# A change to a kernel

A Trainium2 kernel in raw Bass. Each change is traced through the code before it is run; then its result is given, and at the end why.

## The inputs

From the reference program:

~~~python
kernel_name = 'mk_lm_tower_d1_tok_ids1024_r4_716155'
~~~

The reference program's inputs, by name, type and shape:

~~~text
x: int32 [16, 128]
mask_BS_i1_0: int32 [16, 128]
L0_tok_word_emb: float32 [30522, 256]
L0_tok_pos_emb: float32 [128, 256]
L0_tok_type_emb: float32 [2, 256]
L0_tok_gamma: float32 [256]
L0_tok_beta: float32 [256]
L0_attn_Wk: float32 [256, 256]
L0_attn_Wq: float32 [256, 256]
L0_attn_Wv: float32 [256, 256]
L0_attn_Wo: float32 [256, 256]
L0_attn_bo: float32 [256]
L0_attn_kln_w: float32 [16]
L0_attn_kln_b: float32 [16]
L0_attn_qln_w: float32 [16]
L0_attn_qln_b: float32 [16]
L0_ffn_gate_w: float32 [8, 256]
L0_ffn_expert_bias: float32 [8]
L0_ffn_w1: float32 [8, 256, 704]
L0_ffn_w2: float32 [8, 704, 256]
L0_ffn_w3: float32 [8, 256, 704]
~~~

## The kernel

This version passes the check below. Parts that the changes do not touch are left out, as marked.

~~~python
from contextlib import ExitStack
import concourse.bass as bass
import concourse.mybir as mybir
P = 128
B = 16
D = 256
DK = D // P
H = 16
HD = D // H
HP = 32
HB = DK
RG = P // HP
GROUPS = H // RG
E = 8
# ... lines 15 to 25 left out
WARM_START, WARM_FIRST, WARM_EXPERTS = 32, 14, 12
QK_BANK, VY_BANK, T_BANK, O_BANK = 4, 5, 6, 7
GATE_AT = 320
MAGIC = float(0x5F3759DF)
BATCH = ((0, 8), (8, 12), (12, 15), (15, 16))
def spread(ap, axis, count):
    ap = ap.unsqueeze(axis)
    shape = list(ap.shape)
    shape[axis] = count
    return ap.broadcast_to(shape)
def build_tower(nc, ids, types, word, rows, w_qkv, w_o, head_cols, gate_t, w1, w3, w2, out):
    f32, bf16, f16 = mybir.dt.float32, mybir.dt.bfloat16, mybir.dt.float16
    i32, u32 = mybir.dt.int32, mybir.dt.uint32
    ALU, ACT, AX = mybir.AluOpType, mybir.ActivationFunctionType, mybir.AxisListType
    x2_dram = nc.dram_tensor("x2_rows", (TOK, XW), f32).ap()
    ctx = ExitStack()
    with ctx:
        def sb(name, shape, dt=f32):
            return ctx.enter_context(nc.sbuf_tensor(name, shape, dt))
        def sem(name):
            return ctx.enter_context(nc.semaphore(name))
# ... lines 47 to 50 left out
        wo_sb = sb("wo_sb", [P, DK, D])
# ... lines 52 to 59 left out
        identb = sb("identb", [P, P], bf16)
        upper = sb("upper", [P, P], bf16)
        onesb = sb("onesb", [P, P], bf16)
        mask = sb("mask", [P, P], bf16)
# ... lines 64 to 66 left out
        mv = sb("mv", [P, 3, 2])
        eps = sb("eps", [P, 3])
        veps = sb("veps", [P, 3])
        rstd = sb("rstd", [P, 3])
        neghalf = sb("neghalf", [P, 1])
        v_late = sb("v_late", [P, H * HP])
        ss = sb("ss", [P, 2 * H])
        sse = sb("sse", [P, 2 * H])
        guess = sb("guess", [P, 2 * H], i32)
        nwt = sb("nwt", [P, 2, 2 * H])
        rqk = sb("rqk", [P, 2 * H])
# ... lines 78 to 80 left out
        oT = sb("oT", [P, DK, P])
        x2 = [sb(f"x2_{p}", [P, D]) for p in range(2)]
        x2T = sb("x2T", [P, DK, P])
        logits = sb("logits", [P, B, E])
# ... lines 85 to 113 left out
        PS = ctx.enter_context(nc.psum_tensor("PS", [P, 8, 512], f32))
        h_all = arena[:, 0:B * D].rearrange("p (b d) -> p b d", d=D)
        qkn = arena[:, B * D:B * D + 2 * D]
        o_raw = arena[:, B * D + 2 * D:B * D + 2 * D + H * HP]
        rden = sb("rden", [P, H])
# ... lines 119 to 122 left out
        aT = [front[:, p * D:(p + 1) * D].rearrange("p (k s) -> p k s", k=DK) for p in range(2)]
        a_n, x_base, tmp, o_n = (front[:, at:at + D] for at in (512, 768, 1024, 1792))
# ... lines 125 to 130 left out
        sq = late[:, 3 * D:5 * D]
        x_in = [x_pair[:, p * D:(p + 1) * D] for p in range(2)]
# ... lines 133 to 135 left out
        gamma, beta, bo = rows_sb[:, 3, :], rows_sb[:, 4, :], rows_sb[:, 5, :]
        probs, probsT = work[0], work[1]
# ... lines 138 to 144 left out
        ranks = PS[:, QK_BANK, 0:(B + 1) * E].rearrange("p (b e) -> p b e", e=E)
# ... lines 146 to 162 left out
        pool_chain, dve_chain = sem("pool_chain"), sem("dve_chain")
        x_base_ready, x_summed, pool_bo = sem("x_base_ready"), sem("x_summed"), sem("pool_bo")
        var_e, var_a, var_f, var_qk = sem("var_e"), sem("var_a"), sem("var_f"), sem("var_qk")
        rstd_e, rstd_a, rstd_f, rstd_qk = sem("rstd_e"), sem("rstd_a"), sem("rstd_f"), sem("rstd_qk")
        x_used, a_ready = sem("x_used"), sem("a_ready")
        aT_ps, aT_ready, qk_done, v_done, v_ready, sq_ready = (
            sem("aT_ps"), sem("aT_ready"), sem("qk_done"), sem("v_done"), sem("v_ready"), sem("sq_ready"))
        qkn_ready, qk_ps, qk_ready = sem("qkn_ready"), sem("qk_ps"), sem("qk_ready")
        s_done, max_done, exp_done = sem("s_done"), sem("max_done"), sem("exp_done")
        probsT_ps, probsT_ready, pv_done, o_ready = (
            sem("probsT_ps"), sem("probsT_ready"), sem("pv_done"), sem("o_ready"))
        o_raw_ready, o_back, oT_ps, oT_ready, wo_done = (
            sem("o_raw_ready"), sem("o_back"), sem("oT_ps"), sem("oT_ready"), sem("wo_done"))
        x2_ready, x2T_ps, x2T_ready = sem("x2_ready"), sem("x2T_ps"), sem("x2T_ready")
        x2_stored = [sem(f"x2_stored{p}") for p in range(2)]
        gate_done, logits_read = sem("gate_done"), sem("logits_read")
        gmax_ready, gexp_ready, score_ready = sem("gmax_ready"), sem("gexp_ready"), sem("score_ready")
        chosen_ready, rank_done, lanes_ready, picked = (
            sem("chosen_ready"), sem("rank_done"), sem("lanes_ready"), sem("picked"))
# ... lines 182 to 192 left out
        def wait(eng, s, n):
            if isinstance(n, int):
                n = min(n, B)
                if n <= 0:
                    return
            eng.wait_ge(s, n)
        def chain(eng, s):
            k = [0]
            def link(ins):
                k[0] += 1
                ins.then_inc(s, 1)
                eng.wait_ge(s, k[0])
# ... lines 205 to 209 left out
        def valid(t):
            return not isinstance(t, int) or 0 <= t < B
# ... lines 212 to 219 left out
        def at_step(t, n):
            return isinstance(t, int) and t == n
# ... lines 222 to 228 left out
        def _(sp):
# ... lines 230 to 232 left out
            sp.dma_start(rows_sb[:, 1:3, :],
                         spread(rows[P:P + 2, :], 0, P)).then_inc(ld_first, 16)
            sp.dma_start(rows_sb[:, 3:6, :],
                         spread(rows[P + 2:P + 5, :], 0, P)).then_inc(ld_small, 16)
            sp.dma_start(ebias[:, :], spread(rows[P + 5, 0:E], 0, P)).then_inc(ld_small, 16)
# ... lines 238 to 254 left out
            def step(t, p, half):
                u = t - 2
                if at_step(t, B):
                    sp.wait_ge(v_done, B)
                    sp.wait_ge(var_qk, B)
                    sp.wait_ge(s_done, RG * B)
                    load_expert(E - 1)
                if valid(u):
                    sp.wait_ge(x2_ready, u + 1)
                    sp.dma_start(x2_dram[bass.ds(u * P, P), 0:D], x2[p][:, :]).then_inc(x2_stored[p], 16)
                    sp.dma_start(out[bass.ds(u * P, P), :],
                                 h_all[:, bass.ds(u, 1), :].rearrange("p o d -> p (o d)")).then_inc(h_stored, 16)
# ... lines 267 to 276 left out
        def _(pool):
# ... lines 278 to 287 left out
            def constants_1():
# ... lines 289 to 291 left out
                g.tensor_copy(identb[:, :], ident[:, :]).then_inc(pool_const, 1)
# ... lines 293 to 313 left out
            def gather(u, q, link):
                wait(pool, x_used, u - 1)
                link(g.tensor_copy(idx[q][:, :], ids_sb[:, bass.ds(u, 1)]))
                g.indirect_dma_start(x_in[q][:, :], None, word,
                                     bass.IndirectOffsetOnAxis(idx[q][:, :], 0)).then_inc(gathered[q], 16)
            def power(c, done, link):
                link(g.tensor_tensor(veps[:, c:c + 1], mv[:, c, 1:2], eps[:, c:c + 1], ALU.add))
                g.tensor_tensor(rstd[:, c:c + 1], veps[:, c:c + 1], neghalf[:, :], ALU.pow).then_inc(done, 1)
            def qk_power(u, link):
                pool.wait_ge(var_qk, u + 1)
                y0, a, b = guess[:, :].bitcast(f32), nwt[:, 0, :], nwt[:, 1, :]
                link(g.tensor_tensor(a, y0, y0, ALU.mult))
                link(g.tensor_tensor(a, a, sse[:, :], ALU.mult))
                link(g.tensor_scalar(b, a, 0.375, -1.25, ALU.mult, ALU.add))
                link(g.tensor_tensor(b, b, a, ALU.mult))
                link(g.tensor_scalar(b, b, 1.875, None, ALU.add))
                link(g.tensor_tensor(b, b, y0, ALU.mult))
                link(g.tensor_tensor(a, b, b, ALU.mult))
                link(g.tensor_tensor(a, a, sse[:, :], ALU.mult))
                link(g.tensor_scalar(a, a, -0.5, 1.5, ALU.mult, ALU.add))
                g.tensor_tensor(rqk[:, :], a, b, ALU.mult).then_inc(rstd_qk, 1)
            def step(t, p, half):
                link, clear = chain(pool, pool_chain)
                u = t - 2
# ... lines 338 to 346 stand in the diff
                    if at_step(t, -AHEAD):
                        constants_1()
                        pool.wait_ge(prep_done, 1)
                u = t + 4
# ... lines 351 to 356 stand in the diff
                    hu = h_all[:, bass.ds(u, 1), :].rearrange("p o d -> p (o d)")
                    g.tensor_tensor(hu, hu, bo, ALU.add).then_inc(pool_bo, 1)
                u = t + 5
                if valid(u):
                    wait(pool, x_summed, u)
# ... lines 362 to 371 stand in the diff
                    constants_3()
                clear()
            attention(pool, step)
            pool.wait_ge(rstd_f, B)
            pool.wait_ge(pv_done, B)
            g.memset(w2_sb[FT:P, :, FK - 1, :], 0.0).then_inc(pads_ready, 1)
            for p in range(2):
                g.memset(hT_sb[p][FT:P, FK - 1, :], 0.0).then_inc(pads_ready, 1)
            pool.wait_ge(pads_ready, 3)
            pool.wait_ge(src_ready, 1)
            for p in range(2):
                pool.wait_ge(x2_stored[p], 16 * B // 2)
            pool.wait_ge(score_stored, 16 * len(BATCH))
            pool.wait_ge(table_done, 1)
            def gather_tile(t, p, link):
                link(g.tensor_copy(src_c[p][:, :], src_i[:, bass.ds(t, 1)]))
                g.indirect_dma_start(xg_sb[p], None, x2_dram,
                                     bass.IndirectOffsetOnAxis(src_c[p][:, :], 0)).then_inc(xg_loaded[p], 16)
            def scatter(t, p, link):
                pool.wait_ge(y_ready, t + 1)
                link(g.tensor_copy(dst_c[p][:, :], dest_i[:, bass.ds(t, 1)]))
                g.indirect_dma_start(out, bass.IndirectOffsetOnAxis(dst_c[p][:, :], 0), y_sb[p][:, :],
                                     None, compute_op=ALU.add).then_inc(y_stored[p], 16)
# ... lines 395 to 421 left out
        def _(act):
# ... lines 423 to 425 left out
            act.dma_start(wo_sb[:, :, :], w_o.rearrange("(k p) n -> p k n", p=P)).then_inc(ld_rest, 16)
            act.dma_start(gate_sb[:, :, :], gate_t.rearrange("(k p) n -> p k n", p=P)).then_inc(ld_rest, 16)
            def gate_exponentials(b):
                s0, s1 = BATCH[b]
                act.wait_ge(gmax_ready, b + 1)
                a.activation(score[:, s0:s1, :], score[:, s0:s1, :], ACT.Exp).then_inc(gexp_ready, 1)
            def step(t, p, half):
                def exponentials(r):
                    act.wait_ge(max_done, RG * t + r + 1)
                    for g in range(GROUPS):
                        c = r * GROUPS + g
                        last = a.activation(probs[:, c * P:(c + 1) * P], PS[:, r, g * P:(g + 1) * P], ACT.Exp,
                                            bias=nmax[:, c:c + 1])
                    last.then_inc(exp_done, 1)
# ... lines 440 to 446 stand in the diff
                    a.activation(x2T[:, :, :].rearrange("p k s -> p (k s)"), PS[:, T_BANK, 0:D],
                                 ACT.Copy).then_inc(x2T_ready, 1)
                def values_out(u):
                    act.wait_ge(v_done, u + 1)
                    wait(act, pv_done, u - 1)
                    a.activation(v_aug[1 - p][:, :, 0:HD], PS[:, VY_BANK, 0:D].rearrange("p (h s) -> p h s", s=HD),
                                 ACT.Copy).then_inc(v_ready, 1)
                def outputs_out(u):
                    act.wait_ge(pv_done, u + 1)
                    wait(act, o_back, u)
                    a.activation(o_raw, PS[:, O_BANK, :], ACT.Copy).then_inc(o_raw_ready, 1)
                def normalized_out(u):
                    act.wait_ge(oT_ps, u + 1)
                    wait(act, wo_done, u)
                    a.activation(oT[:, :, :].rearrange("p k s -> p (k s)"), PS[:, O_BANK, 0:D],
                                 ACT.Copy).then_inc(oT_ready, 1)
                def queries_and_keys_out(u):
                    act.wait_ge(qk_ps, u + 1)
                    if not isinstance(u, int) or u > 0:
                        act.wait_ge(s_done, RG * u)
                    for dst, at, c in ((qT[0], 0, 0), (qT[1], 0, 2), (kT, D, 4)):
                        last = a.activation(dst.rearrange("p b s -> p (b s)"), PS[:, T_BANK, at:at + D],
                                            ACT.Identity, scale=cols_sb[:, c:c + 1], bias=cols_sb[:, c + 1:c + 2])
                    last.then_inc(qk_ready, 1)
                def squares(u):
# ... lines 472 to 508 stand in the diff
                    gate_exponentials(1)
                if at_step(t, B):
                    gate_exponentials(2)
                if at_step(t, B + 1):
                    gate_exponentials(3)
            act.wait_ge(pool_const, 2)
            a.activation(gmax[:, 0:1], ident[:, 0:1], ACT.Exp)
            act.wait_ge(ld_small, 48)
            act.wait_ge(spare_init, 16)
            act.wait_ge(prep_done, 2)
            attention(act, step)
            def weights_in(t, p):
                e = act.value_load(er_i[0:1, bass.ds(t, 1)], min_val=0, max_val=E - 1)
                if not isinstance(t, int) or t >= 2:
                    act.wait_ge(w13_done, t - 1)
                a.activation(ws[p][:, 0:1, :], w13_sb[:, bass.ds(e, 1), 0, :], ACT.Copy).then_inc(w_a_ready, 1)
            def x_out(t, p):
                act.wait_ge(xT_tr, t + 1)
                a.activation(xT_sb[p].rearrange("p k s -> p (k s)"), PS[:, T_BANK, 0:D], ACT.Copy).then_inc(xT_ready, 1)
            def silu(t, p):
                act.wait_ge(w13_done, t + 1)
                if not isinstance(t, int) or t >= 2:
# ... lines 531 to 545 left out
        def _(dve):
# ... lines 547 to 555 left out
            v.tensor_tensor(type_diff, type_diff, rows_sb[:, 1, :], ALU.subtract).then_inc(prep_done, 1)
            def scale_queries():
                v.tensor_scalar(cols_sb[:, 0:4], cols_sb[:, 0:4], HD ** -0.5, None,
                                ALU.mult).then_inc(prep_done, 1)
            def center_weights():
                dve.wait_ge(ld_qkv, 16)
                for kk in range(DK):
# ... lines 563 to 566 left out
                    v.tensor_tensor(wqk, wqk, spread(mean, 2, HD),
                                    ALU.add).then_inc(prep_done, 1)
            def stats(link, src, c, var):
                link(v.bn_stats(st6[:, c, :], src))
                v.bn_aggr(mv[:, c, :], st6[:, c, :]).then_inc(var, 1)
            def normalize(dst, src, c):
                return v.tensor_scalar(dst, src, mv[:, c, 0:1], rstd[:, c:c + 1], ALU.subtract, ALU.mult)
            def row(u):
                return h_all[:, bass.ds(u, 1), :].rearrange("p o d -> p (o d)")
            def gate_shift(b, link):
                s0, s1 = BATCH[b]
                dve.wait_ge(logits_read, s1)
                link(v.tensor_reduce(gmax[:, s0:s1], logits[:, s0:s1, :], axis=AX.X, op=ALU.max))
                v.tensor_tensor(score[:, s0:s1, :], logits[:, s0:s1, :], spread(gmax[:, s0:s1], 2, E),
                                ALU.subtract).then_inc(gmax_ready, 1)
            def gate_scores(b, link):
# ... lines 583 to 586 left out
                v.tensor_tensor(score[:, s0:s1, :], score[:, s0:s1, :], spread(grs[:, s0:s1], 2, E),
                                ALU.mult).then_inc(score_ready, 1)
# ... lines 589 to 591 left out
            def best_two(s0, s1, link):
                for s in range(s0, s1):
                    last = v.max(top8[:, s, :], biased[:, s, :])
                link(last)
                for s in range(s0, s1):
                    last = v.max_index(topi[:, s, :], top8[:, s, :], biased[:, s, :])
                link(last)
            def choose(b, link):
                s0, s1 = BATCH[b]
                link(v.tensor_copy(topf[:, :, s0:s1], topi[:, s0:s1, 0:TOPK].rearrange("p b c -> p c b")))
                shape = [P, TOPK, s1 - s0, E]
                link(v.tensor_tensor(oneh[:, :, s0:s1, :],
                                     iota_e[:, :].unsqueeze(1).unsqueeze(1).broadcast_to(shape),
                                     topf[:, :, s0:s1].unsqueeze(3).broadcast_to(shape), ALU.is_equal))
                v.tensor_tensor(chosen[:, s0:s1, :], oneh[:, 0, s0:s1, :], oneh[:, 1, s0:s1, :],
                                ALU.add).then_inc(chosen_ready, 1)
            def picked_ranks(source, s0, s1, link):
                picks[0] += 1
                v.tensor_tensor(ranked[:, :, s0:s1, :], oneh[:, :, s0:s1, :],
                                spread(source[:, s0:s1, :], 1, TOPK), ALU.mult).then_inc(picked, 1)
                dve.wait_ge(picked, picks[0])
                link(v.tensor_reduce(rank[:, :, s0:s1], ranked[:, :, s0:s1, :], axis=AX.X, op=ALU.add))
                link(v.tensor_copy(rank_i[:, :, s0:s1], rank[:, :, s0:s1]))
            def lane_rows(b, link):
                s0, s1 = BATCH[b]
                link(v.tensor_scalar(lane_i[:, :, s0:s1], rank_i[:, :, s0:s1], P - 1, None, ALU.bitwise_and))
                link(v.tensor_copy(lane[:, :, s0:s1], lane_i[:, :, s0:s1]))
                for c in range(TOPK):
                    last = v.tensor_tensor(lanes[:, c, s0:s1, :], spread(iota_lane[:, :], 1, s1 - s0),
                                           spread(lane[:, c, s0:s1], 2, P), ALU.is_equal)
                last.then_inc(lanes_ready, 1)
            def step(t, p, half):
                link, clear = chain(dve, dve_chain)
                def maxima(r):
                    dve.wait_ge(s_done, RG * t + r + 1)
                    v.tensor_reduce(nmax[:, RG * r:RG * r + RG], PS[:, r, :].rearrange("p (g s) -> p g s", s=P),
                                    axis=AX.X, op=ALU.max, negate=True).then_inc(max_done, 1)
# ... lines 629 to 673 stand in the diff
                    dve.wait_ge(x_base_ready, u + 1)
                    dve.wait_ge(gathered[p], 16 * (half(4) + 1))
                    v.tensor_tensor(x, x, x_base, ALU.add).then_inc(x_summed, 1)
                    dve.wait_ge(x_summed, u + 1)
                    stats(link, x, 0, var_e)
# ... lines 679 to 687 stand in the diff
                    wait(dve, aT_ps, u)
# ... lines 689 to 697 stand in the diff
                if at_step(t, B - 5):
                    gate_shift(0, link)
                if at_step(t, B - 4):
                    gate_scores(0, link)
                    best_two(0, 4, link)
                if at_step(t, B - 3):
                    best_two(4, 8, link)
                    choose(0, link)
                    gate_shift(1, link)
                if at_step(t, B - 2):
                    gate_scores(1, link)
                    best_two(*BATCH[1], link)
                    choose(1, link)
                if at_step(t, B - 1):
                    dve.wait_ge(rank_done, 1)
                    dve.wait_ge(qk_ps, B)
                    dve.wait_ge(pv_done, B - 1)
                    picked_ranks(ranks, *BATCH[0], link)
                    lane_rows(0, link)
                if at_step(t, B):
# ... lines 718 to 733 stand in the diff
            k[0] = 0
            def link(ins):
                k[0] += 1
                ins.then_inc(route_step, 1)
                dve.wait_ge(route_step, k[0])
            gate_shift(3, link)
            dve.wait_ge(rank_done, 3)
            picked_ranks(ranks, *BATCH[2], link)
            gate_scores(3, link)
            best_two(*BATCH[3], link)
            choose(3, link)
            dve.wait_ge(oT_ps, B)
            lane_rows(2, link)
            dve.wait_ge(rank_done, 4)
            link(v.tensor_tensor(over[:, :, :], spread(counts, 2, RB), spread(steps16[:, :], 1, E), ALU.is_gt))
            link(v.tensor_reduce(ntile[:, :], over[:, :, :], axis=AX.X, op=ALU.add))
            link(v.tensor_tensor(prior[:, :, :], below[:, :, :], spread(ntile[:, :], 1, E), ALU.mult))
            v.tensor_reduce(base[:, :], prior[:, :, :], axis=AX.X, op=ALU.add).then_inc(base_ready, 1)
            dve.wait_ge(base_ready, 1)
            link(v.tensor_tensor(based[:, :, :], ranks[:, 0:B, :], spread(base[:, :], 1, B), ALU.add))
            picked_ranks(based, 0, B, link)
# ... lines 755 to 757 left out
            for c in range(TOPK):
                link(v.tensor_tensor(eq[:, c, :, :], spread(iota_tile[:, :], 1, B), spread(tile_at[:, c, :], 2, NTP),
                                     ALU.is_equal))
                v.tensor_tensor(eq_id[:, c, :, :], eq[:, c, :, :], spread(token[:, :], 2, NTP),
                                ALU.mult).then_inc(eq_ready, 1)
# ... lines 763 to 765 left out
            v.tensor_scalar(er_i[:, :], er[:, :], -1.0, None, ALU.add).then_inc(er_ready, 1)
            dve.wait_ge(table_done, 1)
            v.tensor_scalar(src_i[:, :], table, -1.0, 0.0, ALU.add, ALU.max).then_inc(src_ready, 1)
            link(v.tensor_scalar(empty[:, :], table, 0.5, spare[:, :], ALU.is_lt, ALU.mult))
            v.scalar_tensor_tensor(dest_i[:, :], table, -1.0, empty[:, :], ALU.add, ALU.add).then_inc(dest_ready, 1)
            def weights_in(t, p):
# ... lines 772 to 774 left out
                v.tensor_copy(ws[p][:, 1:2, :], w13_sb[:, bass.ds(e, 1), 1, :]).then_inc(w_v_ready, 1)
                return e
            def scale(t, p, n, e):
                dve.wait_ge(xg_loaded[p], 16 * n)
                v.tensor_scalar(xg_sb[p][:, 0:D], xg_sb[p][:, 0:D], xg_sb[p][:, bass.ds(e + D, 1)], None,
                                ALU.mult).then_inc(xs_ready, 1)
            def times(t, p):
# ... lines 782 to 785 left out
                v.tensor_tensor(hT_sb[p][0:FT, FK - 1, :], s_sb[p][0:FT, FK - 1, :], up_ps[p][FT:P, FK - 1, 0, :],
                                ALU.mult).then_inc(hh_ready, 1)
            def y_out(t, p, stored):
# ... lines 789 to 791 left out
                v.tensor_copy(y_sb[p][:, :], PS[:, 7, 0:D]).then_inc(y_ready, 1)
# ... lines 793 to 808 left out
        def _(pe):
            n = nc.tensor
            def transposes(src, count, bank, at=0):
                for i in range(count):
                    last = n.transpose(PS[:, bank, at + i * P:at + (i + 1) * P], src[:, i * P:(i + 1) * P],
                                       ident[:, :])
                return last
            def keep_warm(count):
                for _ in range(count):
                    n.matmul(PS[:, 0, :], identb[:, :], spread(identb[:, :], 1, GROUPS), start=True, stop=True)
            def head_column(h):
                return h % 8 // 2 * GROUPS + h // 8 * 2 + h % 2
            def rank(b):
                s0, s1 = BATCH[b]
                pe.wait_ge(chosen_ready, b + 1)
                if b == 0:
                    pe.wait_ge(qkn_ready, B)
                else:
                    pe.wait_ge(picked, b)
                n.matmul(ranks[:, s0:s1, :], upper[:, :], chosen[:, s0:s1, :], start=(b == 0), stop=False,
                         skip_group_check=True)
                for s in range(s0, s1):
                    last = n.matmul(ranks[:, s + 1:B + 1, :], onesb[:, :], spread(chosen[:, s, :], 1, B - s),
                                    start=False, stop=(s == B - 1), skip_group_check=True)
# ... lines 833 to 843 stand in the diff
                            rows = slice(HP * r, HP * r + HP)
                            last = n.matmul(PS[:, r, g * P:(g + 1) * P], qT[g % 2][rows, g // 2, :], kT[rows, g // 2, :],
                                            start=False, stop=True, skip_group_check=True)
                            if g == GROUPS - 1:
                                last.then_inc(s_done, 1)
                def outputs(u):
# ... lines 850 to 855 stand in the diff
                        last = n.matmul(PS[HP * i:HP * i + HP, O_BANK, h // RG * P:(h // RG + 1) * P],
                                        v_aug[1 - p][:, h, :], probsT[:, at:at + P], start=True, stop=True)
                    last.then_inc(pv_done, 1)
                def outputs_back(u):
                    pe.wait_ge(o_raw_ready, u + 1)
                    transposes(o_raw, GROUPS, O_BANK).then_inc(o_back, 1)
                def outputs_to_rows(u):
                    pe.wait_ge(o_ready, u + 1)
# ... lines 864 to 870 stand in the diff
                                        start=(k == 0), stop=(k == DK - 1))
                    last.then_inc(done, 1)
# ... lines 873 to 879 stand in the diff
                    for k in range(DK):
# ... lines 881 to 946 stand in the diff
            attention(pe, step)
            rank(2)
            rank(3)
            pe.wait_ge(lanes_ready, len(BATCH))
            for c in range(TOPK):
                pe.wait_ge(eq_ready, c + 1)
                for s in range(B):
                    last = n.matmul(table, lanes[:, c, s, :], eq_id[:, c, s, :], start=(c == 0 and s == 0),
                                    stop=(c == TOPK - 1 and s == B - 1))
            last.then_inc(table_done, 1)
            keep_warm(WARM_EXPERTS)
# ... lines 958 to 960 left out
            def x_in_t(t, p):
                pe.wait_ge(xs_ready, t + 1)
                if not isinstance(t, int) or t > 0:
                    pe.wait_ge(xT_ready, t)
                transposes(xg_sb[p], DK, T_BANK).then_inc(xT_tr, 1)
            def up(t, p):
# ... lines 967 to 971 left out
                for i in range(FK):
                    for c, at in enumerate((i * P, F + FT + i * P) if i < FK - 1 else (i * P,)):
                        for k in range(DK):
                            last = n.matmul(up_ps[p][:, i, c, :], ws[p][:, k, at:at + P], xT_sb[p][:, k, :],
                                            start=(k == 0), stop=(k == DK - 1))
                last.then_inc(w13_done, 1)
            def down(t, p, e):
# ... lines 979 to 983 left out
                for i in range(FK):
                    last = n.matmul(PS[:, 7, 0:D], hT_sb[p][:, i, :], w2_sb[:, bass.ds(e, 1), i, :],
                                    start=(i == 0), stop=(i == FK - 1))
                last.then_inc(w2_done, 1)
# ... lines 988 to 1035 left out
~~~

## The check

Each version is built for the chip and then run in the instruction-level simulator with its race detector on. The run must end, and the outputs must be finite and agree with the reference within bounds. A version can fail by a data race, a semaphore race, a deadlock, NaN or inf, wrong values, a read of memory that it has not written, or a refusal by the build. The simulator fills memory that was never written with NaN and refuses most reads of bytes that still belong to an earlier tile.

## Change 1, to the kernel above

~~~diff
--- before.py
+++ after.py
@@ -338,9 +338,6 @@
                 if valid(u):
                     pool.wait_ge(var_f, u + 1)
                     power(2, rstd_f, link)
-                u = t + 1
-                if valid(u):
-                    qk_power(u, link)
                 u = t + 5
                 if valid(u):
                     gather(u, 1 - p, link)
@@ -351,6 +348,13 @@
                 if valid(u):
                     pool.wait_ge(var_e, u + 1)
                     power(0, rstd_e, link)
+                u = t + 2
+                if valid(u):
+                    qk_power(u, link)
+                u = t + 4
+                if valid(u):
+                    pool.wait_ge(var_a, u + 1)
+                    power(1, rstd_a, link)
                 u = t + 3
                 if valid(u):
                     pool.wait_ge(a_ready, u + 1)
@@ -362,10 +366,6 @@
                     link(g.tensor_copy(tcol[:, :], typesf[:, bass.ds(u, 1)]))
                     link(g.tensor_scalar(x_base, type_diff, tcol[:, :], None, ALU.mult))
                     g.tensor_tensor(x_base, x_base, pos_t0, ALU.add).then_inc(x_base_ready, 1)
-                u = t + 4
-                if valid(u):
-                    pool.wait_ge(var_a, u + 1)
-                    power(1, rstd_a, link)
                 if at_step(t, 1 - AHEAD):
                     constants_2()
                 if at_step(t, 2 - AHEAD):
@@ -440,7 +440,7 @@
                 def transposed(r):
                     act.wait_ge(probsT_ps, RG * t + r + 1)
                     wait(act, pv_done, t)
-                    a.activation(probsT[:, r * 512:(r + 1) * 512], PS[:, r, :], ACT.Copy).then_inc(probsT_ready, 1)
+                    a.activation(probsT[:, r * 512:(r + 1) * 512], PS[:, T_BANK if r == RG - 1 else r, :], ACT.Copy).then_inc(probsT_ready, 1)
                 def x2_out(u):
                     act.wait_ge(x2T_ps, u + 1)
                     wait(act, gate_done, u)
@@ -472,37 +472,38 @@
                     act.wait_ge(qk_done, u + 1)
                     wait(act, var_qk, u)
                     a.activation(sq, PS[:, QK_BANK, :], ACT.Square).then_inc(sq_ready, 1)
+                u = t + 2
+                if valid(u):
+                    act.wait_ge(aT_ps, u + 1)
+                    wait(act, v_done, u - 1)
+                    a.activation(aT[p].rearrange("p k s -> p (k s)"), PS[:, O_BANK, 0:D],
+                                 ACT.Copy).then_inc(aT_ready, 1)
                 if valid(t):
                     exponentials(0)
                 if valid(t - 1):
                     outputs_out(t - 1)
                 if valid(t):
                     exponentials(1)
+                if valid(t + 2):
+                    squares(t + 2)
+                if valid(t + 1):
+                    queries_and_keys_out(t + 1)
+                if valid(t):
+                    transposed(0)
                 if valid(t - 2):
                     x2_out(t - 2)
                 if valid(t):
-                    transposed(0)
                     exponentials(2)
                     transposed(1)
+                if valid(t - 1):
+                    normalized_out(t - 1)
+                if valid(t):
                     exponentials(3)
+                    transposed(2)
                 if valid(t + 1):
                     values_out(t + 1)
                 if valid(t):
-                    transposed(2)
-                if valid(t - 1):
-                    normalized_out(t - 1)
-                if valid(t + 1):
-                    queries_and_keys_out(t + 1)
-                if valid(t + 2):
-                    squares(t + 2)
-                if valid(t):
                     transposed(3)
-                u = t + 3
-                if valid(u):
-                    act.wait_ge(aT_ps, u + 1)
-                    wait(act, v_done, u - 1)
-                    a.activation(aT[1 - p].rearrange("p k s -> p (k s)"), PS[:, O_BANK, 0:D],
-                                 ACT.Copy).then_inc(aT_ready, 1)
                 if at_step(t, B - 5):
                     gate_exponentials(0)
                 if at_step(t, B - 3):
@@ -629,45 +630,10 @@
                 if valid(t):
                     maxima(0)
                     maxima(1)
+                    maxima(2)
+                    maxima(3)
                 if at_step(t, B + 1):
                     gate_scores(2, link)
-                u = t - 2
-                if valid(u):
-                    dve.wait_ge(rstd_f, u + 1)
-                    wait(dve, x2T_ps, u - 1)
-                    if not isinstance(u, int) or u >= 2:
-                        dve.wait_ge(x2_stored[p], 16 * half(-2))
-                    normalize(x2[p][:, :], row(u), 2).then_inc(x2_ready, 1)
-                if valid(t):
-                    maxima(2)
-                    maxima(3)
-                u = t + 1
-                if valid(u):
-                    dve.wait_ge(rstd_qk, u + 1)
-                    wait(dve, qk_ps, u)
-                    v.tensor_tensor(qkn.rearrange("p (h s) -> p h s", s=HD),
-                                    PS[:, QK_BANK, :].rearrange("p (h s) -> p h s", s=HD),
-                                    spread(rqk[:, :], 2, HD), ALU.mult).then_inc(qkn_ready, 1)
-                if at_step(t, B):
-                    dve.wait_ge(rank_done, 2)
-                    picked_ranks(ranks, *BATCH[1], link)
-                    lane_rows(1, link)
-                u = t - 1
-                if valid(u):
-                    dve.wait_ge(o_back, u + 1)
-                    wait(dve, oT_ps, u)
-                    po = PS[:, O_BANK, :].rearrange("p (h w) -> p h w", w=HP)
-                    link(v.reciprocal(rden[:, :], po[:, :, HD]))
-                    v.tensor_tensor(o_n.rearrange("p (h s) -> p h s", s=HD), po[:, :, 0:HD],
-                                    spread(rden[:, :], 2, HD), ALU.mult).then_inc(o_ready, 1)
-                if at_step(t, B + 1):
-                    best_two(*BATCH[2], link)
-                    choose(2, link)
-                u = t - 2
-                if valid(u):
-                    dve.wait_ge(gate_done, u + 1)
-                    v.tensor_copy(logits[:, bass.ds(u, 1), :].rearrange("p o e -> p (o e)"),
-                                  PS[:, T_BANK, GATE_AT:GATE_AT + E]).then_inc(logits_read, 1)
                 u = t + 4
                 if valid(u):
                     x = x_in[p][:, :]
@@ -679,9 +645,50 @@
                     if at_step(t, -4):
                         dve.wait_ge(ld_small, 48)
                         scale_queries()
+                u = t - 2
+                if valid(u):
+                    dve.wait_ge(rstd_f, u + 1)
+                    wait(dve, x2T_ps, u - 1)
+                    if not isinstance(u, int) or u >= 2:
+                        dve.wait_ge(x2_stored[p], 16 * half(-2))
+                    normalize(x2[p][:, :], row(u), 2).then_inc(x2_ready, 1)
+                u = t + 2
+                if valid(u):
+                    dve.wait_ge(sq_ready, u + 1)
+                    link(v.tensor_reduce(ss[:, :], sq.rearrange("p (h s) -> p h s", s=HD), axis=AX.X, op=ALU.add))
+                    link(v.tensor_scalar(sse[:, :], ss[:, :], 1.0 / HD, 1e-5, ALU.mult, ALU.add))
+                    v.tensor_scalar(guess[:, :], sse[:, :].bitcast(i32), -0.5, MAGIC, ALU.mult,
+                                    ALU.add).then_inc(var_qk, 1)
+                if at_step(t, B):
+                    dve.wait_ge(rank_done, 2)
+                    picked_ranks(ranks, *BATCH[1], link)
+                    lane_rows(1, link)
+                u = t - 1
+                if valid(u):
+                    dve.wait_ge(o_back, u + 1)
+                    wait(dve, oT_ps, u)
+                    po = PS[:, O_BANK, :].rearrange("p (h w) -> p h w", w=HP)
+                    link(v.reciprocal(rden[:, :], po[:, :, HD]))
+                    v.tensor_tensor(o_n.rearrange("p (h s) -> p h s", s=HD), po[:, :, 0:HD],
+                                    spread(rden[:, :], 2, HD), ALU.mult).then_inc(o_ready, 1)
+                u = t + 4
+                if valid(u):
                     dve.wait_ge(var_e, u + 1)
-                    v.scalar_tensor_tensor(tmp, x, mv[:, 0, 0:1], gamma, ALU.subtract,
+                    v.scalar_tensor_tensor(tmp, x_in[p][:, :], mv[:, 0, 0:1], gamma, ALU.subtract,
                                            ALU.mult).then_inc(x_used, 1)
+                if at_step(t, B + 1):
+                    best_two(*BATCH[2], link)
+                    choose(2, link)
+                u = t + 4
+                if valid(u):
+                    dve.wait_ge(x_used, u + 1)
+                    dve.wait_ge(rstd_e, u + 1)
+                    link(v.scalar_tensor_tensor(row(u), tmp, rstd[:, 0:1], beta, ALU.mult, ALU.add))
+                u = t - 2
+                if valid(u):
+                    dve.wait_ge(gate_done, u + 1)
+                    v.tensor_copy(logits[:, bass.ds(u, 1), :].rearrange("p o e -> p (o e)"),
+                                  PS[:, T_BANK, GATE_AT:GATE_AT + E]).then_inc(logits_read, 1)
                 u = t + 3
                 if valid(u):
                     dve.wait_ge(rstd_a, u + 1)
@@ -689,9 +696,6 @@
                     normalize(a_n, row(u), 1).then_inc(a_ready, 1)
                 u = t + 4
                 if valid(u):
-                    dve.wait_ge(x_used, u + 1)
-                    dve.wait_ge(rstd_e, u + 1)
-                    link(v.scalar_tensor_tensor(row(u), tmp, rstd[:, 0:1], beta, ALU.mult, ALU.add))
                     stats(link, row(u), 1, var_a)
                     if at_step(t, -4):
                         center_weights()
@@ -718,16 +722,16 @@
                     gate_shift(2, link)
                 u = t + 2
                 if valid(u):
-                    dve.wait_ge(sq_ready, u + 1)
-                    link(v.tensor_reduce(ss[:, :], sq.rearrange("p (h s) -> p h s", s=HD), axis=AX.X, op=ALU.add))
-                    link(v.tensor_scalar(sse[:, :], ss[:, :], 1.0 / HD, 1e-5, ALU.mult, ALU.add))
-                    v.tensor_scalar(guess[:, :], sse[:, :].bitcast(i32), -0.5, MAGIC, ALU.mult,
-                                    ALU.add).then_inc(var_qk, 1)
+                    dve.wait_ge(rstd_qk, u + 1)
+                    wait(dve, qk_ps, u)
+                    v.tensor_tensor(qkn.rearrange("p (h s) -> p h s", s=HD),
+                                    PS[:, QK_BANK, :].rearrange("p (h s) -> p h s", s=HD),
+                                    spread(rqk[:, :], 2, HD), ALU.mult).then_inc(qkn_ready, 1)
                 u = t - 1
                 if valid(u):
                     dve.wait_ge(wo_done, u + 1)
                     dve.wait_ge(pool_bo, u + 1)
-                    link(v.tensor_tensor(row(u), row(u), PS[:, VY_BANK, D:2 * D], ALU.add))
+                    link(v.tensor_tensor(row(u), row(u), PS[:, O_BANK, D:2 * D], ALU.add))
                     stats(link, row(u), 2, var_f)
                 clear()
             attention(dve, step)
@@ -833,11 +837,14 @@
                 last.then_inc(rank_done, 1)
             def step(t, p, half):
                 edge = isinstance(t, int)
+                def mask_bank(u, r):
+                    if not isinstance(u, int) or u > 0:
+                        if r == RG - 1:
+                            pe.wait_ge(exp_done, RG * u)
+                        else:
+                            pe.wait_ge(probsT_ready, RG * (u - 1) + r + 1)
+                    n.matmul(PS[:, r, :], identb[:, :], spread(mask[:, :], 1, GROUPS), start=True, stop=True)
                 def scores():
-                    for r in range(RG):
-                        if not edge or t > 0:
-                            pe.wait_ge(probsT_ready, RG * (t - 1) + r + 1)
-                        n.matmul(PS[:, r, :], identb[:, :], spread(mask[:, :], 1, GROUPS), start=True, stop=True)
                     pe.wait_ge(qk_ready, t + 1)
                     for g in range(GROUPS):
                         for r in range(RG):
@@ -850,6 +857,8 @@
                     pe.wait_ge(probsT_ready, RG * u + RG)
                     pe.wait_ge(v_ready, u + 1)
                     wait(pe, aT_ready, u + 4)
+                    if edge and t + 2 >= B:
+                        wait(pe, var_f, u)
                     wait(pe, oT_ready, u)
                     for h in range(H):
                         i, at = h % RG, head_column(h) * P
@@ -864,7 +873,11 @@
                     transposes(o_n, DK, O_BANK).then_inc(oT_ps, 1)
                 def keys_to_rows(r):
                     pe.wait_ge(exp_done, RG * t + r + 1)
-                    transposes(probs[:, r * 512:(r + 1) * 512], GROUPS, r).then_inc(probsT_ps, 1)
+                    if r == RG - 1:
+                        wait(pe, logits_read, t - 1)
+                        wait(pe, qk_ready, t + 2)
+                    transposes(probs[:, r * 512:(r + 1) * 512], GROUPS,
+                               T_BANK if r == RG - 1 else r).then_inc(probsT_ps, 1)
                 def project(u, a, bank, w0, w, done):
                     for k in range(DK):
                         last = n.matmul(PS[:, bank, 0:w], a[:, k, :], wqkv_sb[:, k, w0:w0 + w],
@@ -873,7 +886,7 @@
                 def x2_to_rows(u):
                     pe.wait_ge(x2_ready, u + 1)
                     wait(pe, logits_read, u)
-                    wait(pe, qk_ready, u + 3)
+                    wait(pe, qk_ready, u + 4)
                     transposes(x2[p], DK, T_BANK).then_inc(x2T_ps, 1)
                 def gate(u):
                     pe.wait_ge(x2T_ready, u + 1)
@@ -881,66 +894,70 @@
                         last = n.matmul(PS[:, T_BANK, GATE_AT:GATE_AT + E], x2T[:, k, :], gate_sb[:, k, :],
                                         start=(k == 0), stop=(k == DK - 1))
                     last.then_inc(gate_done, 1)
-                if at_step(t, 0):
+                if valid(t):
+                    scores()
+                u = t + 2
+                if valid(u):
+                    pe.wait_ge(a_ready, u + 1)
+                    wait(pe, var_f, u - 3)
+                    wait(pe, aT_ready, u)
+                    transposes(a_n, DK, O_BANK).then_inc(aT_ps, 1)
+                u = t + 1
+                if valid(u):
+                    pe.wait_ge(qkn_ready, u + 1)
+                    if not edge or t > 0:
+                        pe.wait_ge(probsT_ready, RG * t)
+                    transposes(qkn, 2 * DK, T_BANK).then_inc(qk_ps, 1)
+                if valid(t - 1):
+                    outputs(t - 1)
+                u = t + 2
+                if valid(u):
+                    pe.wait_ge(aT_ready, u + 1)
+                    wait(pe, qkn_ready, u)
+                    project(u, aT[p], QK_BANK, 0, 2 * D, qk_done)
+                if at_step(t, -1):
+                    keep_warm(WARM_FIRST)
                     pe.wait_ge(pool_const, 4)
                     pe.wait_ge(ld_rest, 32)
-                if valid(t):
-                    scores()
-                if valid(t - 1):
-                    outputs(t - 1)
-                if at_step(t, -1):
-                    keep_warm(WARM_FIRST)
-                if valid(t - 2):
-                    x2_to_rows(t - 2)
                 if valid(t):
                     keys_to_rows(0)
                 if valid(t - 1):
                     outputs_back(t - 1)
+                if valid(t):
+                    keys_to_rows(1)
                 u = t + 1
                 if valid(u):
                     pe.wait_ge(aT_ready, u + 1)
                     wait(pe, v_ready, u)
-                    wait(pe, var_f, u - 2)
                     project(u, aT[1 - p], VY_BANK, 2 * D, D, v_done)
-                if valid(t):
-                    keys_to_rows(1)
+                if valid(t - 2):
+                    x2_to_rows(t - 2)
+                if valid(t - 1):
+                    outputs_to_rows(t - 1)
                 if valid(t - 2):
                     gate(t - 2)
+                if valid(t + 1):
+                    mask_bank(t + 1, 0)
                 if valid(t):
                     keys_to_rows(2)
-                u = t + 1
-                if valid(u):
-                    pe.wait_ge(qkn_ready, u + 1)
-                    wait(pe, logits_read, t - 1)
-                    transposes(qkn, 2 * DK, T_BANK).then_inc(qk_ps, 1)
-                if valid(t - 1):
-                    outputs_to_rows(t - 1)
-                u = t + 2
-                if valid(u):
-                    pe.wait_ge(aT_ready, u + 1)
-                    wait(pe, qkn_ready, u)
-                    project(u, aT[p], QK_BANK, 0, 2 * D, qk_done)
+                if valid(t + 1):
+                    mask_bank(t + 1, 1)
+                u = t - 1
+                if valid(u):
+                    pe.wait_ge(oT_ready, u + 1)
+                    for k in range(DK):
+                        last = n.matmul(PS[:, O_BANK, D:2 * D], oT[:, k, :], wo_sb[:, k, :],
+                                        start=(k == 0), stop=(k == DK - 1))
+                    last.then_inc(wo_done, 1)
                 if at_step(t, B - 2):
                     rank(0)
                 if at_step(t, B - 1):
                     rank(1)
                 if valid(t):
                     keys_to_rows(3)
-                u = t - 1
-                if valid(u):
-                    pe.wait_ge(oT_ready, u + 1)
-                    wait(pe, v_ready, u + 3)
-                    wait(pe, var_f, u)
-                    for k in range(DK):
-                        last = n.matmul(PS[:, VY_BANK, D:2 * D], oT[:, k, :], wo_sb[:, k, :],
-                                        start=(k == 0), stop=(k == DK - 1))
-                    last.then_inc(wo_done, 1)
-                u = t + 3
-                if valid(u):
-                    pe.wait_ge(a_ready, u + 1)
-                    wait(pe, oT_ready, t)
-                    wait(pe, aT_ready, u)
-                    transposes(a_n, DK, O_BANK).then_inc(aT_ps, 1)
+                if valid(t + 1):
+                    mask_bank(t + 1, 3)
+                    mask_bank(t + 1, 2)
             pe.wait_ge(pool_const, 2)
             keep_warm(WARM_START)
             pe.wait_ge(prep_done, 2 + DK)
~~~

### Trace

1. Hunks in order.
 - Pool: `qk_power` moves from u=t+1 to u=t+2, after `power(0)`. `power(1)` moves ahead of the `a_ready` wait. Touches rqk, nwt, rstd, var_qk, var_a.
 - ACT: `transposed(3)` reads T_BANK. aT copy moves from u=t+3 at the end to u=t+2 at the start, into `aT[p]`. Squares and q/k move earlier.
 - DVE: `maxima` grouped; x sum and stats earlier; sq reduction mid-step; qkn from u=t+1 to u=t+2 at the end; output sum reads O_BANK D:2D.
 - PE: `mask_bank` issued one step ahead; a_n transposes at u=t+2; qkn transposes at the front; keys_to_rows(3) into T_BANK; wo into O_BANK D:2D; several waits swapped.

2. Prologue, by hand. Index 0 is gathered at t=-5, summed at -4, and a_n(0) is made at -3. At t=-2 PE waits `a_ready` 1, transposes into O_BANK, ACT copies to aT[0], PE projects QK(0), ACT squares, DVE makes var_qk 1, Pool makes rstd_qk 1, DVE makes qkn(0). At t=-1 PE transposes qkn(0) and projects V(0) from `aT[1 - p]` = aT[0]. It waits `pool_const` 4 and `ld_rest` 32, then masks banks 0, 1, 3, 2. At t=0 scores waits qk_ready 1, from ACT at -1. Every producer exists. `keep_warm(WARM_FIRST)` hits bank 0 before `mask_bank(0, 0)`, so it wipes nothing.

3. Do the early masks survive until the scores? Scores use `start=False` and depend on data and bits the mask left. After `mask_bank(t+1, 0)` PE writes bank 2 (keys 2), O_BANK, QK_BANK (rank) and T_BANK (keys 3). After masks 3 and 2 the next instruction is scores. Banks 0 and 1 are untouched between. Are the old contents read? Banks 0-2 wait `probsT_ready` 4t+r+1. Bank 3 waits `exp_done` 4(t+1), which is its last reader now that transposes go to T_BANK; DVE's maxima(3) precedes through max_done. Closed.

4. T_BANK cycle at t=5. qkn(6) waits `probsT_ready` 20, which is transposed(3) of step 4, and scores already waited qk_ready 6. x2(3) waits logits_read 3 and qk_ready 7, the copy of qkn(6). gate(3) waits x2T_ready 4. keys_to_rows(3) waits exp_done 24, logits_read 4, qk_ready 7. Each writer follows the previous reader. At t=15 no qkn transposes run, so what orders x2(13) after transposed(3) of step 14? outputs(14) waits `probsT_ready` 60 and is earlier on PE. At t=16 outputs(15) waits 64. At t=17 the only earlier users are x2 and gate, ordered by logits_read 15. No gap.

5. O_BANK at t=5. a_n(7) waits var_f 4: the sum for u=3, read from D:2D in step 4, is done. outputs(4) waits aT_ready 8. outputs_back waits o_raw_ready 5, outputs_to_rows waits o_ready 5, and wo waits oT_ready 5. DVE reads D:2D after wo_done 5; step 6 begins with var_f 5. With no a_n from t=14, `if edge and t + 2 >= B` adds var_f t-1: 13, 14, 15 at t=14, 15, 16, each covering the previous wo. wo's start clears bits over the whole bank, but no accumulation is open there. No two engines meet in this bank.

6. VY_BANK now carries V only. Its dropped var_f wait guarded the D:2D half, which has moved. V(t+1) waits v_ready t+1, enough for the last copy.

7. QK_BANK and aT. QK(t+2) waits qkn_ready t+2, the read of item t+1, and the squares came before that. aT[p] for t+2 overwrites aT of t; `wait(act, v_done, u - 1)` is t+1, V(t) done, and QK(t) is older on PE. rank(0) at 14 waits qkn_ready 16, incremented by DVE at step 13.

8. Deadlock walk, step t. PE scores needs ACT of t-1. a_n(t+2) and qkn(t+1) need DVE of t-1. ACT copies aT; outputs proceeds; QK(t+2) projects. DVE reaches the sq reduction after maxima, x sum and x2; Pool's power(2) needs only the previous step. ACT runs exp 0, outputs_out, exp 1, squares, q/k, transposed 0. PE's keys 0, back, keys 1, V and x2 need nothing later than that. PE outputs_to_rows needs o_ready, which DVE makes before tmp. ACT then x2_out, exp 2, transposed 1, normalized_out; PE gate needs x2T_ready, wo needs oT_ready, keys 3 needs exp 3 and logits_read. ACT's transposed(2) needs keys 2, before wo on PE. No cycle.

9. Pool against DVE. Pool order is power(0), qk_power(t+2), power(1), then a_ready. DVE order is var_e, var_qk, rstd_e wait, a_ready, var_a, rstd_qk wait. Pool's power(1) wait on var_a comes after rstd_qk is produced, and DVE needs rstd_a of t+4 only next step. Holds.

10. Does power(1) overwrite rstd[:, 1] while `normalize(a_n, row(u), 1)` reads it? Formerly the a_ready wait stood between. Now the order is var_a u+1, incremented by a bn_aggr queued behind that normalize and a linked bn_stats. The Trainium skill calls the VectorE queue strict FIFO. The passing code uses this kind of order in `best_two`, where only `link(last)` covers eight instructions that the next ones read, so the detector accepts it. Closed, with that reliance.

11. Other scratch. tmp waits var_e and row(u) waits x_used and rstd_e. gather waits x_used u-1, after all x_in reads. qkn's rewrite waits qk_ps u. sse is rewritten only after DVE waited rstd_qk. nmax is rewritten after scores, whose masks waited exp_done 4t. v_aug waits pv_done u-1.

12. Tail. picked_ranks at 15 waits rank_done 1, qk_ps 16 (PE step 14) and pv_done 15 (early in PE step 15). PE rank(1) waits picked 1, and nothing DVE does before it needs keys 3 of that step: logits(13) needs gate(13), earlier on PE. At t=16 rank_done 2 is met, and gate_scores(2) at 17 needs ACT's end of 16. Aliases of gate scratch with front or late are in lines left out, so a_n's transposes, now read one step later, cannot be checked against them.

13. Operands: transposes and activations keep fp32 PSUM, 512 columns at most, and no tensor is added.

14. Weighing: no fault was found on the printed lines. The riskiest new access is the T_BANK write by keys_to_rows(3), closed by `wait(pe, logits_read, t - 1)`, `wait(pe, qk_ready, t + 2)` and the later `probsT_ready, RG * t`. Residual risk lies in unseen aliases. The forecast is a pass.

Verdict before the run: it passes the check (chance of passing: 85 in 100).

### Result

The version passed the check. It also gave the right result on a Trainium2 chip.

## Why change 1 passed

A near version failed with a data race:

~~~text
PsumBankConflict: PSUM bank conflict (core 0): PE WRITE(PS) and the earlier DVE READ(PS) both use PSUM bank 7, partitions 0-31, and nothing orders them: the earlier instruction is DVE instruction #372 and engine PE is only synchronized with DVE instructions through #371.
Prior Instruction I-2235 : DVE TensorTensor wait:S[pool_bo]>=13 out=[dt.float32@arena_set+3072:[[5632, 128], [1, 256]]] in=[dt.float32@arena_set+3072:[[5632, 128], [1, 256]], dt.float32@PS_set+3840:[[4096, 128], [1, 256]]] op=AluOpType.add  update:S[dve_chain]++1
[cut]
~~~

From that version to this one:

~~~diff
--- before.py
+++ after.py
@@ -858,4 +858,6 @@
                     pe.wait_ge(v_ready, u + 1)
                     wait(pe, aT_ready, u + 4)
+                    if edge and t + 2 >= B:
+                        wait(pe, var_f, u)
                     wait(pe, oT_ready, u)
                     for h in range(H):
~~~

The easiest place to break is bank 7 (`O_BANK`), which now also holds the `wo` product in `D:2 * D`. DVE reads that half late, at u=t-1, and signals `var_f` afterwards.

In the middle steps, PE's first write to the bank in a step is the a_n transposes. They follow `wait(pe, var_f, u - 3)` with u=t+2, a count of t-1, so the previous step's read is done. For t=14 and later, u=t+2 reaches 16 and that block is gone. `outputs(t - 1)` then writes the bank first, guarded by `if edge and t + 2 >= B:` and `wait(pe, var_f, u)`. This asks for 13, 14 and 15 at t=14, 15 and 16.

The near version lacks exactly those two lines. Its message names the DVE add that waits `pool_bo` >= 13, on arena offset 3072 = 12*256 and PS offset 3840 = 7*512+256. That is row(12), read in step 13. The PE write is likely that of `outputs(13)` at t=14; the message does not identify the PE instruction beyond its bank and partitions.

The deciding rule comes from the message and the PSUM skill page: two engines on one bank and quadrant must be ordered, even at different columns.

The trace in hindsight. The forecast was right. Step 5 decided it: it found that the a_n transposes end at t=14 and that the added edge wait covers the previous sum with 13, 14, 15. The near run confirms that reading.

Step 10 has a false number: "only `link(last)` covers eight instructions". `best_two` is called on (0, 4), (4, 8) and batches of 4, 3 and 1, so one `link(last)` covers at most four. Its conclusion about `rstd[:, 1]` stands, since bn_aggr follows the normalize and the linked bn_stats in DVE order.

Step 12 left the scratch aliases open on omitted lines; the passing run settles that for the simulator, and the chip run gave right values.

To carry over. When a PSUM read moves to a bank whose ordering wait sits in a pipelined block, check the last steps where `valid(u)` drops that block, and find which remaining write comes first and what orders it after the previous read.
